# A change to a kernel

A Trainium2 kernel in Tile for eight cores. Each change is traced through the code before it is run; then its result is given, and at the end why.

## The inputs

From the reference program:

~~~python
kernel_name = 'mk_recurrent_d1_jaxref_r8_84aeb4'
~~~

The reference program's inputs, by name, type and shape, before any split over the cores:

~~~text
L0_attn_hidden_states: bfloat16 [4, 512, 512]
L0_attn_W_in: bfloat16 [2048, 512]
L0_attn_conv_w: bfloat16 [1024, 4]
L0_attn_conv_b: bfloat16 [1024]
L0_attn_Wx: bfloat16 [64, 1024]
L0_attn_dt_ln_w: bfloat16 [32]
L0_attn_b_ln_w: bfloat16 [16]
L0_attn_c_ln_w: bfloat16 [16]
L0_attn_Wdt: bfloat16 [1024, 32]
L0_attn_dt_bias: bfloat16 [1024]
L0_attn_A: bfloat16 [1024, 16]
L0_attn_D_param: bfloat16 [1024]
L0_attn_W_out: bfloat16 [512, 1024]
L0_ffn_w_gate: bfloat16 [1376, 512]
L0_ffn_w_up: bfloat16 [1376, 512]
L0_ffn_w_down: bfloat16 [512, 1376]
~~~

## The kernel

This version passes the check below.

~~~python
from concourse import mybir
import concourse.bass as bass
from concourse.libnrt import CoreAddress, get_dma_mask_from_physical
from concourse.replica_groups import logical_to_physical_core_id
AF = mybir.ActivationFunctionType
ALU = mybir.AluOpType
AX = mybir.AxisListType
BF = mybir.dt.bfloat16
F32 = mybir.dt.float32
POOL = mybir.EngineType.Pool
ACT = mybir.EngineType.Activation
G8 = [list(range(8))]
T = 512
H = 512
N = 16
R = 32
DJ = 4
IT = 6
CHUNKS = [(0, 128), (128, 256), (384, 128)]
UGS = [(0, 128), (128, 256), (384, 128)]
EXP_SET = "natural_log_exp_and_others"
SILU_SET = "silu_and_others"
def input_shard_spec():
    return {
        "L0_attn_hidden_states": (("core_a", "core_b"), None, None),
        "L0_attn_conv_w": ("hbm", None),
        "L0_attn_conv_b": ("hbm",),
        "L0_attn_Wx": (None, "hbm"),
        "L0_attn_Wdt": ("hbm", None),
        "L0_attn_dt_bias": ("hbm",),
        "L0_attn_A": ("hbm", None),
        "L0_attn_D_param": ("hbm",),
        "L0_attn_W_out": (None, "hbm"),
        "L0_ffn_w_gate": ("hbm", None),
        "L0_ffn_w_up": ("hbm", None),
        "L0_ffn_w_down": (None, "hbm"),
    }
def _route(arm, r):
    core = arm.logical - arm.logical % 8 + r
    phys = logical_to_physical_core_id(core, arm.node_id_4)
    dst = CoreAddress.from_physical(phys)
    mask = get_dma_mask_from_physical(arm.pa.phys, phys)
    return dict(pid=dst.pnc, routing_id=dst.rid, dma_engine_mask=mask)
def _incs(arm, src, dst):
    base = arm.logical - arm.logical % 8
    a = logical_to_physical_core_id(base + src, arm.node_id_4)
    b = logical_to_physical_core_id(base + dst, arm.node_id_4)
    return bin(get_dma_mask_from_physical(a, b)).count("1")
def kernel(tc, ins, outs):
    nc = tc.nc
    out = outs[0]
    g = {k.replace("L0_attn_", "").replace("L0_ffn_", ""): v for k, v in ins.items()}
    x_d = g["hidden_states"]
    NC_ = len(CHUNKS)
    with (
        tc.sbuf_pool(name="const", bufs=1) as cp,
        tc.sbuf_pool(name="work", bufs=2) as wp,
        tc.sbuf_pool(name="alias", bufs=1) as ap_,
        tc.sbuf_pool(name="hq", bufs=3) as hq,
        tc.psum_pool(name="psb", bufs=2) as psb,
        tc.psum_pool(name="psm", bufs=2) as psm,
        tc.psum_pool(name="psf", bufs=1) as psf,
        tc.psum_pool(name="psy", bufs=1) as psy,
        tc.tile_pool(name="dram", bufs=1, space=bass.MemoryType.DRAM) as dp,
        tc.manual_schedule(engines={ACT}),
    ):
        def C(shape, dt, name):
            return cp.tile(shape, dt, name=name)
        x_sb = ap_.tile([128, 4, H], BF, name="x_sb", tag="a1")
        xv = x_d[0, :, :].rearrange("(b p) h -> p b h", p=128)
        nc.scalar.dma_start(out=x_sb[:, 0, :], in_=xv[:, 0, :])
        nc.scalar.dma_start(out=x_sb[:, 1, :], in_=xv[:, 1, :])
        nc.scalar.preload_act_table_set(EXP_SET)
        nc.scalar.dma_start(out=x_sb[:, 2:4, :], in_=xv[:, 2:4, :])
        def vec4(name, w):
            t = C([128, 4, w], BF, name + "_sb")
            nc.sync.dma_start(out=t[:], in_=g[name][:, :].rearrange("(j p) n -> p j n", p=128))
            return t
        pid = nc.sync.partition_id()
        p = nc.sync.snap(pid % 2)
        wuT = ap_.tile([128, 4, 512], BF, name="wuT", tag="a2")
        wgT = C([128, 4, 512], BF, "wgT")
        wxT = C([128, 4, 64], BF, "wxT")
        woT = C([128, 4, 512], BF, "woT")
        fgT = C([128, 4, 688], BF, "fgT")
        fuT = C([128, 4, 688], BF, "fuT")
        fdT = C([128, IT, 512], BF, "fdT")
        Win = g["W_in"]
        convw_b = vec4("conv_w", 4)
        nc.sync.dma_start_transpose(out=wuT[:], in_=Win[bass.ds(p * 512, 512), :])
        nc.sync.dma_start_transpose(out=wxT[:], in_=g["Wx"][:, :])
        rows = C([1, 512], BF, "rows")
        nc.sync.dma_start(out=rows[:], in_=g["conv_b"][:].rearrange("(o n) -> o n", o=1))
        wdt_b = vec4("Wdt", R)
        wdtT = C([33, 4, 128], BF, "wdtT")
        nc.sync.dma_start(out=wdtT[32:33, :, :], in_=g["dt_bias"][:].rearrange("(o j n) -> o j n", o=1, j=4))
        lnw = C([128, 64], BF, "lnw")
        for nm, o, w in (("dt_ln_w", 0, 32), ("b_ln_w", 32, 16), ("c_ln_w", 48, 16)):
            nc.sync.dma_start(
                out=lnw[:, o:o + w],
                in_=g[nm][:].rearrange("(o n) -> o n", o=1).to_broadcast([128, w]))
        A_b = vec4("A", N)
        D_b = C([128, 4], BF, "D_b")
        nc.sync.dma_start(out=D_b[:], in_=g["D_param"][:].rearrange("(j p) -> p j", p=128))
        xo = C([128, 4, 256], BF, "xo")
        ident = C([128, 128], BF, "ident")
        nc.gpsimd.memset(ident[:], 0.0)
        nc.gpsimd.affine_select(
            out=ident[:], in_=ident[:], compare_op=ALU.not_equal, fill=1.0, base=0,
            pattern=[[-1, 128]], channel_multiplier=1)
        eps5 = C([128, 1], F32, "eps5")
        nc.gpsimd.memset(eps5[:], 1e-5)
        mhalf = C([128, 8], F32, "mhalf")
        nc.gpsimd.memset(mhalf[:], -0.5)
        rinv = C([128, 3], F32, "rinv")
        nc.gpsimd.memset(rinv[:], 1.0 / 16)
        nc.gpsimd.memset(rinv[:, 0:1], 1.0 / 32)
        ones = C([1, 512], BF, "ones")
        nc.gpsimd.memset(ones[:], 1.0)
        uraw = C([128, 4, 3 + T], BF, "uraw")
        nc.gpsimd.memset(uraw[:, :, 0:3], 0.0)
        NA = 6
        LA = 4
        idx16 = C([128, 128, N], BF, "idx16")
        nc.gpsimd.tensor_copy(idx16[:], ident[:].rearrange("p (t o) -> p t o", o=1).to_broadcast([128, 128, N]))
        a_bufs = []
        for i in range(NA):
            t = C([128, 1024], F32, f"abuf{i}")
            tl = CHUNKS[0][1]
            nc.gpsimd.memset(t[:].rearrange("p (n t) -> p n t", t=tl)[:, :, 0:1], 0.0)
            a_bufs.append(t)
        zcol = C([128, 8], F32, "zcol")
        nc.gpsimd.memset(zcol[:], 0.0)
        gath = C([128, 8, 4, 256], BF, "gath")
        last_memset = nc.gpsimd.memset(gath[:].rearrange("p a b c -> p (a b c)").bitcast(F32), 0.0)
        cw_f = C([128, 4, 4], F32, "cw_f")
        nc.vector.tensor_copy(cw_f[:], convw_b[:])
        dconv = ap_.tile([128, 4, 4, 128], BF, name="dconv", tag="a3")
        dD = C([128, 4, 128], BF, "dD")
        A_f = C([128, 4, N], F32, "A_f")
        D_f = C([128, 4], F32, "D_f")
        xnT = C([128, 4, T], BF, "xnT")
        st = C([128, 4, 6], F32, "st")
        mv = C([128, 4, 2], F32, "mv")
        rs = C([128, 4], F32, "rs")
        xn = x_sb
        u = C([128, 4, T], BF, "u")
        gs = C([128, 4, T], BF, "gs")
        fga = C([128, IT, T], BF, "fga")
        delta = C([128, 4, T], F32, "delta")
        diagB = C([128, 4, 128, N], BF, "diagB")
        duT = C([128, 4, 512], BF, "duT")
        Cbc = C([128, N, T], BF, "Cbc")
        ssm_s = C([128, 4, 64], F32, "ssm_s")
        ssm_r = C([128, 4, 64], F32, "ssm_r")
        s_r = C([128, 4, 256], BF, "s_r")
        f_r = C([128, 4, 256], BF, "f_r")
        gsil = C([128, 4, 256], BF, "gsil")
        act = fga
        p0 = C([128, 4, N], BF, "p0")
        a0 = C([128, 4, N], F32, "a0")
        ct_d = dp.tile([N, T], BF, name="ct_d")
        def ln_stage(bl):
            for b in bl:
                nc.vector.bn_stats(st[:, b, :], x_sb[:, b, :])
                nc.vector.bn_aggr(mv[:, b, :], st[:, b, :])
            b0, b1 = bl[0], bl[-1] + 1
            nc.scalar.activation(rs[:, b0:b1], mv[:, b0:b1, 1], AF.Ln, bias=eps5[:])
            nc.scalar.activation(rs[:, b0:b1], rs[:, b0:b1], AF.Exp, scale=-0.5)
            for b in bl:
                nc.vector.tensor_scalar(
                    xn[:, b, :], x_sb[:, b, :], mv[:, b, 0:1], rs[:, b:b + 1],
                    ALU.subtract, ALU.mult)
                pt = psm.tile([128, 4, 128], BF, name="pt", tag="mm")
                for k in range(4):
                    nc.tensor.transpose(pt[:, k, :], xn[:, b, k * 128:(k + 1) * 128], ident[:])
                nc.vector.tensor_copy(xnT[:, :, b * 128:(b + 1) * 128], pt[:])
        def u_stage(t0, tl):
            w = 4 if tl == 128 else 2
            def tile_():
                return psb.tile([128, w, 1024 // w], F32, name="pu", tag="pb")
            for j0 in range(0, 4, w):
                pu = tile_()
                for jj in range(w):
                    j = j0 + jj
                    for k in range(4):
                        nc.tensor.matmul(pu[:, jj, 0:tl], wuT[:, k, j * 128:(j + 1) * 128],
                                         xnT[:, k, t0:t0 + tl], start=k == 0, stop=k == 3)
                nc.vector.tensor_copy(uraw[:, j0:j0 + w, 3 + t0:3 + t0 + tl], pu[:, :, 0:tl])
            for j0 in range(0, 4, w):
                pc = tile_()
                for jj in range(w):
                    j = j0 + jj
                    for k in range(4):
                        nc.tensor.matmul(pc[:, jj, 0:tl], dconv[:, j, k, :],
                                         uraw[:, j, t0 + k:t0 + k + tl], start=k == 0, stop=False)
                    nc.tensor.matmul(pc[:, jj, 0:tl], rows[0:1, j * 128:(j + 1) * 128],
                                     ones[:, 0:tl], start=False, stop=True)
                nc.scalar.activation(u[:, j0:j0 + w, t0:t0 + tl], pc[:, :, 0:tl], AF.Silu)
        fst = {}
        lazy = {}
        def fsb():
            if "f" not in lazy:
                lazy["f"] = ap_.tile([128, 2, 4, 256], BF, name="f_sb", tag="a2")
            return lazy["f"]
        def ssb():
            if "s" not in lazy:
                lazy["s"] = ap_.tile([128, 2, 4, 256], BF, name="s_sb", tag="a3")
            return lazy["s"]
        def u2_mm(t0):
            pu = psf.tile([128, 4, 128], F32, name="pu2", tag="ff")
            for j in range(4):
                for k in range(4):
                    nc.tensor.matmul(pu[:, j, :], wuT[:, k, j * 128:(j + 1) * 128],
                                     xnT[:, k, t0:t0 + 128], start=k == 0, stop=k == 3)
            fst[0] = pu
        def u2_ev(t0):
            nc.scalar.copy(uraw[:, :, 3 + t0:3 + t0 + 128], fst[0][:])
        def conv2_mm(t0):
            pc = psf.tile([128, 4, 128], F32, name="pc2", tag="ff")
            for j in range(4):
                for k in range(4):
                    nc.tensor.matmul(pc[:, j, :], dconv[:, j, k, :],
                                     uraw[:, j, t0 + k:t0 + k + 128], start=k == 0, stop=False)
                nc.tensor.matmul(pc[:, j, :], rows[0:1, j * 128:(j + 1) * 128],
                                 ones[:, 0:128], start=False, stop=True)
            fst[0] = pc
        def conv2_ev(t0):
            nc.scalar.copy(u[:, :, t0:t0 + 128], fst[0][:])
        def ssm_mm(t0, tl):
            nb = tl // 128
            pss = psm.tile([128, 4, 64], F32, name="pss", tag="mm")
            for bb in range(nb):
                for j in range(4):
                    nc.tensor.matmul(pss[:, bb, :], u[:, j, t0 + bb * 128:t0 + (bb + 1) * 128],
                                     wxT[:, j, :], start=j == 0, stop=j == 3)
            b0 = t0 // 128
            nc.vector.tensor_copy(ssm_s[:, b0:b0 + nb, :], pss[:, 0:nb, :])
        def gate_mm(j):
            pg = psf.tile([128, T], F32, name="pg", tag="ff")
            for k in range(4):
                nc.tensor.matmul(pg[:], wgT[:, k, j * 128:(j + 1) * 128], xnT[:, k, :], start=k == 0, stop=k == 3)
            fst[0] = pg
        def gate_ev(j):
            nc.scalar.copy(gs[:, j, :], fst[0][:])
        nst = {}
        def norm_a(c):
            t0, tl = CHUNKS[c]
            b0, nb = t0 // 128, tl // 128
            sm = wp.tile([128, nb, 64], F32, name="sm", tag=f"sm{nb}")
            nc.vector.tensor_add(sm[:], ssm_s[:, b0:b0 + nb, :], ssm_r[:, b0:b0 + nb, :])
            sq = wp.tile([128, nb, 64], F32, name="sq", tag=f"sq{nb}")
            nc.vector.tensor_mul(sq[:], sm[:], sm[:])
            ss = wp.tile([128, nb, 3], F32, name="ss", tag=f"ss{nb}")
            nc.vector.reduce_sum(ss[:, :, 0:1], sq[:, :, 0:32], axis=AX.X)
            nc.vector.reduce_sum(ss[:, :, 1:3], sq[:, :, 32:64].rearrange("p b (g n) -> p b g n", g=2), axis=AX.X)
            nc.vector.tensor_mul(ss[:], ss[:], rinv[:].rearrange("p (o g) -> p o g", o=1).to_broadcast([128, nb, 3]))
            nc.vector.tensor_scalar(ss[:], ss[:], 1e-6, None, ALU.add)
            rr = wp.tile([128, nb, 3], F32, name="rr", tag=f"rr{nb}")
            nc.gpsimd.tensor_tensor(rr[:].rearrange("p b g -> p (b g)"), ss[:].rearrange("p b g -> p (b g)"),
                                    mhalf[:, 0:3 * nb], ALU.pow)
            sw = wp.tile([128, nb, 64], F32, name="sw", tag=f"sw{nb}")
            nc.vector.tensor_mul(sw[:], sm[:], lnw[:].rearrange("p (o g) -> p o g", o=1).to_broadcast([128, nb, 64]))
            nbt = wp.tile([128, nb, 96], BF, name="nb", tag=f"nb{nb}")
            nc.gpsimd.memset(nbt[:, :, 32:64], 1.0)
            nc.vector.tensor_mul(nbt[:, :, 0:32], sw[:, :, 0:32], rr[:, :, 0:1].to_broadcast([128, nb, 32]))
            nc.vector.tensor_mul(nbt[:, :, 64:96].rearrange("p b (g n) -> p b g n", g=2),
                                 sw[:, :, 32:64].rearrange("p b (g n) -> p b g n", g=2),
                                 rr[:, :, 1:3].rearrange("p b (g o) -> p b g o", o=1).to_broadcast([128, nb, 2, 16]))
            ptn = psm.tile([96, nb, 128], BF, name="ptn", tag="mm")
            for bb in range(nb):
                nc.tensor.transpose(ptn[:, bb, :], nbt[:, bb, :], ident[:])
            smT = wp.tile([96, tl], BF, name="smT", tag=f"smT{nb}")
            nc.vector.tensor_copy(smT[:], ptn[:].rearrange("p b t -> p (b t)"))
            nc.sync.dma_start(out=ct_d[:, t0:t0 + tl], in_=smT[80:96, :])
            for h in range(2):
                nc.sync.dma_start(
                    out=Cbc[:, h * 8:h * 8 + 8, t0:t0 + tl],
                    in_=ct_d[h * 8:h * 8 + 8, t0:t0 + tl].rearrange("(o n) t -> o n t", o=1).to_broadcast([128, 8, tl]))
            nst[c] = (nbt, smT)
        def mk_diag(c, bb):
            t0, tl = CHUNKS[c]
            nbt, _ = nst[c]
            nc.vector.tensor_tensor(
                diagB[:, t0 // 128 + bb, :, :], idx16[:],
                nbt[:, bb, 64:80].rearrange("p (o n) -> p o n", o=1).to_broadcast([128, 128, N]),
                ALU.mult)
        zst = {}
        y2 = ap_.tile([128, 4, T], BF, name="y2", tag="a1")
        def nb_z(c, j0):
            t0, tl = CHUNKS[c]
            w = 2 if c == 0 else 512 // tl
            _, smT = nst[c]
            pz = psm.tile([128, w, tl], F32, name="pz", tag="mm")
            for jj in range(w):
                nc.tensor.matmul(pz[:, jj, :], wdtT[:, j0 + jj, :], smT[0:33, :], start=True, stop=True)
            zt = wp.tile([128, 512], F32, name="zt", tag="zt")[:, 0:w * tl].rearrange("p (w t) -> p w t", w=w)
            nc.vector.tensor_scalar(zt, pz[:], 40.0, None, ALU.min)
            zst[c, j0] = (pz, zt)
        def nb_sp(c, j0):
            pz, zt = zst[c, j0]
            nc.scalar.activation(zt, zt, AF.Exp)
            nc.scalar.activation(zt, zt, AF.Ln, bias=1.0)
        def nb_du(c, j0):
            t0, tl = CHUNKS[c]
            w = 2 if c == 0 else 512 // tl
            js = slice(j0, j0 + w)
            pz, zt = zst[c, j0]
            nc.vector.tensor_tensor(delta[:, js, t0:t0 + tl], zt, pz[:], ALU.max)
            du = wp.tile([128, 512], BF, name="du", tag="du")[:, 0:w * tl].rearrange("p (w t) -> p w t", w=w)
            nc.vector.tensor_mul(du, delta[:, js, t0:t0 + tl], u[:, js, t0:t0 + tl])
            zst[c, j0] = du
        def nb_T(c, j0):
            t0, tl = CHUNKS[c]
            w, nb = (2 if c == 0 else 512 // tl), tl // 128
            du = zst[c, j0]
            ptd = psm.tile([128, nb, w, 128], BF, name="ptd", tag="mm")
            for b2 in range(nb):
                for jj in range(w):
                    nc.tensor.transpose(ptd[:, b2, jj, :], du[:, jj, b2 * 128:(b2 + 1) * 128], ident[:])
            zst[c, j0] = ptd
        def nb_ev(c, j0):
            t0, tl = CHUNKS[c]
            b0, w, nb = t0 // 128, (2 if c == 0 else 512 // tl), tl // 128
            ptd = zst[c, j0]
            nc.scalar.copy(duT[:, b0:b0 + nb, j0 * 128:(j0 + w) * 128],
                           ptd[:].rearrange("p b j t -> p b (j t)"))
        def a0_mul(c):
            t0, tl = CHUNKS[c]
            nc.vector.tensor_tensor(a0[:], A_f[:], delta[:, :, t0:t0 + 1].to_broadcast([128, 4, N]), ALU.mult)
        def a0_exp(c):
            nc.scalar.activation(a0[:], a0[:], AF.Exp)
        lay = [CHUNKS[0][1]] * NA
        pyt = psy.tile([128, 512], F32, name="pyt")
        order = [(c, j, gr) for c, (t0, tl) in enumerate(CHUNKS) for j in range(4) for gr in range(N * tl // 1024)]
        ngrp = len(order)
        first = {c: order.index((c, 0, 0)) for c in range(NC_)}
        first[NC_] = ngrp
        pbs, hs, qs = {}, {}, {}
        def gparams(gi):
            c, j, gr = order[gi]
            t0, tl = CHUNKS[c]
            G = 1024 // tl
            return c, j, gr, t0, tl, G, gr * G
        def g_exps(gi):
            c, j, gr, t0, tl, G, n0 = gparams(gi)
            k = gi % NA
            at = a_bufs[k][:].rearrange("p (n t) -> p n t", t=tl)
            if lay[k] != tl:
                lay[k] = tl
                nc.scalar.activation(at[:, :, 0:1], zcol[:, 0:G].rearrange("p (g o) -> p g o", o=1), AF.Copy)
            for i in range(G):
                nc.scalar.activation(at[:, i, 1:tl], delta[:, j, t0 + 1:t0 + tl], AF.Exp,
                                     scale=A_f[:, j, n0 + i:n0 + i + 1])
        def g_b(gi):
            c, j, gr, t0, tl, G, n0 = gparams(gi)
            b0, nb = t0 // 128, tl // 128
            pb = psb.tile([128, G, tl], F32, name="pb", tag="pb")
            per = 512 // tl
            for np_ in range(2):
                s0 = np_ * per
                for bb in range(nb):
                    nc.tensor.matmul(
                        pb[:, s0:s0 + per, bb * 128:(bb + 1) * 128],
                        duT[:, b0 + bb, j * 128:(j + 1) * 128],
                        diagB[:, b0 + bb, :, n0 + s0:n0 + s0 + per].rearrange("p t n -> p n t"),
                        start=True, stop=True)
                if c > 0:
                    nc.tensor.matmul(pb[:, s0:s0 + per, 0], ident[:],
                                     p0[:, j, n0 + s0:n0 + s0 + per],
                                     start=False, stop=True, skip_group_check=True)
            pbs[gi] = pb
        def g_scan(gi):
            c, j, gr, t0, tl, G, n0 = gparams(gi)
            h = hq.tile([128, G, tl], BF, name="h", tag="h")
            nc.vector.tensor_tensor_scan(
                h[:].rearrange("p n t -> p (n t)"), a_bufs[gi % NA][:],
                pbs.pop(gi)[:].rearrange("p n t -> p (n t)"), 0.0, ALU.mult, ALU.add)
            hs[gi] = h
        def g_carry(gi):
            c, j, gr, t0, tl, G, n0 = gparams(gi)
            if c + 1 < NC_:
                nc.gpsimd.tensor_copy(p0[:, j, n0:n0 + G], hs[gi][:, :, tl - 1])
        def g_q(gi, eng):
            c, j, gr, t0, tl, G, n0 = gparams(gi)
            q = hq.tile([128, G, tl], BF, name="q", tag="q")
            h = hs.pop(gi)
            qs[gi] = q
            return eng.tensor_tensor(q[:], h[:], Cbc[:, n0:n0 + G, t0:t0 + tl], ALU.mult)
        def py_of(gi):
            c, j, gr, t0, tl, G, n0 = gparams(gi)
            return pyt[:, (j % 2) * 256:(j % 2) * 256 + tl]
        def g_sum(gi):
            c, j, gr, t0, tl, G, n0 = gparams(gi)
            py = py_of(gi)
            if gr == 0:
                nc.tensor.matmul(py, dD[:, j, :], u[:, j, t0:t0 + tl], start=True, stop=False)
            q = qs.pop(gi)
            for i in range(G):
                nc.tensor.matmul(py, ident[:], q[:, i, :], start=False, stop=n0 + i == N - 1)
        def g_y(gi):
            c, j, gr, t0, tl, G, n0 = gparams(gi)
            if n0 + G == N:
                ys = y2[:, j, t0:t0 + tl]
                if c == NC_ - 1:
                    nc.vector.tensor_mul(ys, py_of(gi), gs[:, j, t0:t0 + tl])
                else:
                    nc.scalar.copy(ys, py_of(gi))
        def carry(c, j):
            nc.gpsimd.tensor_tensor(p0[:, j, :], p0[:, j, :], a0[:, j, :], ALU.mult)
        def gating(c):
            t0, tl = CHUNKS[c]
            if c != NC_ - 1:
                nc.vector.tensor_mul(y2[:, :, t0:t0 + tl], y2[:, :, t0:t0 + tl], gs[:, :, t0:t0 + tl])
        ost = {}
        def op_mm(b, j0, j1):
            if j0 == 0:
                ost[b] = psm.tile([128, 512], F32, name="po", tag="mm")
            for j in range(j0, j1):
                nc.tensor.matmul(ost[b][:], y2[:, j, b * 128:(b + 1) * 128], woT[:, j, :],
                                 start=j == 0, stop=j == 3)
        def op_ev(b):
            nc.scalar.copy(ssb()[:, :, b, :], ost.pop(b)[:].rearrange("p (f h) -> p f h", f=2))
        def ffn_gate(it):
            i0 = it * 128 if it < 5 else 560
            pg = psf.tile([128, T], F32, name="fg", tag="ff")
            for k in range(4):
                nc.tensor.matmul(pg[:], fgT[:, k, i0:i0 + 128], xnT[:, k, :], start=k == 0, stop=k == 3)
            fst[0] = pg
        def ffn_gate_ev(it):
            nc.scalar.copy(fga[:, it, :], fst[0][:])
        def silus():
            nc.scalar.preload_act_table_set(SILU_SET)
            t0, tl = UGS[-1]
            nc.scalar.activation(u[:, :, t0:T], u[:, :, t0:T], AF.Silu)
            nc.scalar.activation(gs[:], gs[:], AF.Silu)
            for hh in range(2):
                s = slice(hh * 3, hh * 3 + 3)
                nc.scalar.activation(fga[:, s, :], fga[:, s, :], AF.Silu)
            nc.scalar.preload_act_table_set(EXP_SET)
        def ffn_up(it):
            i0 = it * 128 if it < 5 else 560
            pu = psf.tile([128, T], F32, name="fu", tag="ff")
            for k in range(4):
                nc.tensor.matmul(pu[:], fuT[:, k, i0:i0 + 128], xnT[:, k, :], start=k == 0, stop=k == 3)
            fst[0] = pu
        def ffn_up_ev(it):
            nc.vector.tensor_mul(act[:, it, :], fst[0][:], fga[:, it, :])
        def ffn_down(b):
            pd = psf.tile([128, 512], F32, name="pd", tag="ff")
            for it in range(IT):
                nc.tensor.matmul(pd[:], act[:, it, b * 128:(b + 1) * 128], fdT[:, it, :],
                                 start=it == 0, stop=it == IT - 1)
            fst[0] = pd
        def ffn_down_ev(b):
            nc.scalar.copy(fsb()[:, :, b, :], fst[0][:].rearrange("p (f h) -> p f h", f=2))
        def send_peer(cc, dst, src, sem):
            for arm in tc.SwitchCoreId([POOL], n=128):
                me = arm.logical % 8
                cc.remote_dma(dst, src, remote_sem=cc.sems[sem], **_route(arm, me ^ 1))
            cc.wait_inc(cc.sems[sem], 16, acquire=[dst], expected_ns=1500)
        def late_weights():
            nc.sync.dma_start_transpose(out=wgT[:], in_=Win[bass.ds(p * 512 + 1024, 512), :])
            nc.sync.dma_start_transpose(out=fgT[:], in_=g["w_gate"][:, :])
            nc.sync.dma_start_transpose(out=fuT[:], in_=g["w_up"][:, :])
            for half in range(2):
                o0 = p * 256 if half == 0 else 256 - p * 256
                nc.sync.dma_start_transpose(
                    out=fdT[:, 0:5, half * 256:(half + 1) * 256],
                    in_=g["w_down"][bass.ds(o0, 256), 0:640])
                nc.sync.dma_start_transpose(
                    out=fdT[:, 5:6, half * 256:(half + 1) * 256],
                    in_=g["w_down"][bass.ds(o0, 256), 560:688])
                nc.sync.dma_start_transpose(
                    out=woT[:, :, half * 256:(half + 1) * 256],
                    in_=g["W_out"][bass.ds(o0, 256), :])
            nc.gpsimd.memset(fdT[0:80, 5, :], 0.0)
            nc.sync.dma_start(
                out=xo[:], in_=x_d[0, :, bass.ds(p * 256, 256)].rearrange("(b p) h -> p b h", p=128))
        warm = psf.tile([128, 512], F32, name="warm", tag="ff")
        for i in range(52):
            nc.tensor.matmul(warm[:, 0:128], ident[:], ident[:], start=True, stop=True)
        nbu = UGS[0][1] // 128
        ln_stage(list(range(nbu)))
        for j in range(4):
            for k in range(4):
                if j < 3:
                    nc.vector.tensor_scalar(dconv[:, j, k, :], ident[:], cw_f[:, j, k:k + 1], None, ALU.mult)
                else:
                    nc.scalar.mul(dconv[:, j, k, :], ident[:], cw_f[:, j, k:k + 1])
        for b in range(nbu, 4):
            ln_stage([b])
        nc.scalar.preload_act_table_set(SILU_SET)
        def pin(ins, behind):
            tc.add_manual_dep(ins, behind.ins.name, mybir.DependencyInfo(
                mybir.DependencyClass.NoSync, mybir.DependencyReason.DATA), reason="order")
        b1, b2 = nbu, UGS[-1][0] // 128
        with tc.collective(replica_groups=G8, alternate_barrier_sems=True, shared_outs=[ssm_r[:]], sems=2) as cc:
            pin(cc.barrier_signals[0], last_memset)
            u_stage(*UGS[0])
            ssm_mm(*UGS[0])
            send_peer(cc, ssm_r[:, 0:b1, :], ssm_s[:, 0:b1, :], 0)
            ptw = psm.tile([128, 4, 128], BF, name="ptw", tag="mm")
            for j in range(4):
                nc.tensor.transpose(ptw[0:32, j, :], wdt_b[:, j, :], ident[:])
            nc.vector.tensor_copy(wdtT[0:32, :, :], ptw[0:32, :, :])
            norm_a(0)
            u_stage(*UGS[1])
            ssm_mm(*UGS[1])
            send_peer(cc, ssm_r[:, b1:b2, :], ssm_s[:, b1:b2, :], 1)
        late_weights()
        nc.vector.tensor_copy(A_f[:], A_b[:])
        nc.vector.tensor_copy(D_f[:], D_b[:])
        for j in range(4):
            nc.vector.tensor_scalar(dD[:, j, :], ident[:], D_f[:, j:j + 1], None, ALU.mult)
        nc.scalar.preload_act_table_set(EXP_SET)
        for j0 in (0, 2):
            nb_z(0, j0)
        for j0 in (0, 2):
            nb_sp(0, j0)
        for j0 in (0, 2):
            nb_du(0, j0)
            nb_T(0, j0)
            nb_ev(0, j0)
            if j0 == 0:
                mk_diag(0, 0)
        pre, post = {}, {}
        def P(i, f, *a):
            pre.setdefault(i, []).append((f, a))
        def Q(i, f, *a):
            post.setdefault(i, []).append((f, a))
        def run(d, i):
            for f, a in d.pop(i, []):
                f(*a)
        def slot(i, g_end=ngrp):
            run(pre, i)
            if 0 <= i - 2 < ngrp:
                g_sum(i - 2)
            if 0 <= i - 3 < ngrp:
                g_y(i - 3)
            if i + 1 < ngrp:
                g_b(i + 1)
            if i + LA < ngrp:
                g_exps(i + LA)
            if i < ngrp:
                g_scan(i)
            r = None
            if 0 <= i - 1 < ngrp:
                g_carry(i - 1)
                r = g_q(i - 1, nc.gpsimd)
            run(post, i)
            return r
        t2 = UGS[-1][0]
        for a_, i in ((0, 0), (2, 1)):
            Q(i, nb_z, 1, a_)
            P(i + 1, nb_sp, 1, a_)
            Q(i + 1 + (a_ > 0), nb_du, 1, a_)
            Q(i + 2 + (a_ > 0), nb_T, 1, a_)
            P(i + 3 + (a_ > 0), nb_ev, 1, a_)
        Q(3, a0_mul, 1)
        P(5, a0_exp, 1)
        Q(4, mk_diag, 1, 0)
        Q(5, mk_diag, 1, 1)
        Q(2, u2_mm, t2)
        P(3, u2_ev, t2)
        Q(3, conv2_mm, t2)
        P(4, conv2_ev, t2)
        for j in range(4):
            Q(4 + j, gate_mm, j)
            P(5 + j, gate_ev, j)
        for it in range(IT):
            Q(8 + it, ffn_gate, it)
            P(9 + it, ffn_gate_ev, it)
        S2 = 14
        P(S2, silus)
        Q(S2 + 1, ssm_mm, *UGS[-1])
        for it in range(IT):
            Q(S2 + 1 + it, ffn_up, it)
            Q(S2 + 2 + it, ffn_up_ev, it)
        for b in range(4):
            Q(S2 + 8 + b, ffn_down, b)
            P(S2 + 9 + b, ffn_down_ev, b)
        Q(first[1] - 2, carry, 1, 0)
        man = tc.manual_schedule(engines={POOL, mybir.EngineType.PE, mybir.EngineType.DVE})
        with man:
            g_b(0)
            for gi in range(LA):
                g_exps(gi)
            norm_a(1)
            for gi in range(7):
                slot(gi)
            lastq = slot(7)
            with tc.collective(replica_groups=G8, alternate_barrier_sems=True, shared_outs=[s_r[:], f_r[:], gath[:], ssm_r[:, 3:4, :]], sems=2 + 2 * NC_) as cc:
                def f_exchange():
                    send_peer(cc, f_r[:], fsb()[:, 1, :, :], 0)
                def f_sum():
                    nc.vector.tensor_add(gsil[:], fsb()[:, 0, :, :], f_r[:])
                def f_silu():
                    nc.scalar.preload_act_table_set(SILU_SET)
                    nc.scalar.activation(gsil[:], gsil[:], AF.Silu)
                def s_send(c):
                    t0, tl = CHUNKS[c]
                    bs = slice(t0 // 128, (t0 + tl) // 128)
                    send_peer(cc, s_r[:, bs, :], ssb()[:, 1, bs, :], 2 + c)
                def comb(c):
                    t0, tl = CHUNKS[c]
                    bs = slice(t0 // 128, (t0 + tl) // 128)
                    nbk = tl // 128
                    t1 = wp.tile([128, nbk, 256], BF, name="t1", tag=f"t1{nbk}")
                    nc.vector.tensor_add(t1[:], ssb()[:, 0, bs, :], s_r[:, bs, :])
                    nc.vector.tensor_mul(t1[:], t1[:], gsil[:, bs, :])
                    nc.vector.tensor_add(gath[:, 0, bs, :], t1[:], xo[:, bs, :])
                def gsend(c):
                    t0, tl = CHUNKS[c]
                    bs = slice(t0 // 128, (t0 + tl) // 128)
                    for arm in tc.SwitchCoreId([POOL], n=128):
                        me = arm.logical % 8
                        if me != 0:
                            cc.remote_dma(gath[:, me, bs, :],
                                          gath[:, 0, bs, :], remote_sem=cc.sems[2 + NC_ + c], **_route(arm, 0))
                        else:
                            n = sum(_incs(arm, r, 0) for r in range(1, 8))
                            cc.wait_inc(cc.sems[2 + NC_ + c], n, acquire=[gath[:, 1:8, bs, :]], expected_ns=3000)
                    ov = out[:, t0:t0 + tl, :].rearrange("b (k p) (f h) -> p b f k h", p=128, f=2)
                    if tl == 128:
                        for h in range(4):
                            (nc.scalar if c == NC_ - 1 and h % 2 else nc.sync).dma_start(
                                out=out[h, t0:t0 + 128, :].rearrange("p (f h) -> p f h", f=2),
                                in_=gath[:, 2 * h:2 * h + 2, t0 // 128, :])
                    else:
                        for r in range(8):
                            nc.sync.dma_start(out=ov[:, r // 2, r % 2, :, :], in_=gath[:, r, bs, :])
                def ssm_last():
                    send_peer(cc, ssm_r[:, 3:4, :], ssm_s[:, 3:4, :], 1)
                Q(S2 + 2, ssm_last)
                Q(S2 + 4, norm_a, 2)
                Q(S2 + 4, mk_diag, 2, 0)
                Q(S2 + 4, nb_z, 2, 0)
                P(S2 + 5, nb_sp, 2, 0)
                Q(S2 + 5, nb_du, 2, 0)
                Q(S2 + 5, a0_mul, 2)
                Q(S2 + 6, nb_T, 2, 0)
                P(S2 + 7, nb_ev, 2, 0)
                P(S2 + 7, a0_exp, 2)
                for c in range(1, NC_):
                    gpj = N * CHUNKS[c][1] // 1024
                    for j in range(4):
                        if first[c] + j * gpj - 2 >= 8:
                            Q(first[c] + j * gpj - 2, carry, c, j)
                Q(S2 + 2, gating, 0)
                Q(S2 + 3, op_mm, 0, 0, 4)
                P(S2 + 4, op_ev, 0)
                Q(S2 + 5, s_send, 0)
                Q(S2 + 12, f_exchange)
                Q(S2 + 13, f_sum)
                P(S2 + 15, f_silu)
                e1 = first[2]
                Q(e1 + 2, gating, 1)
                Q(e1 + 3, op_mm, 1, 0, 4)
                P(e1 + 4, op_ev, 1)
                Q(e1 + 4, op_mm, 2, 0, 4)
                P(e1 + 5, op_ev, 2)
                Q(e1 + 5, s_send, 1)
                Q(S2 + 15, comb, 0)
                Q(S2 + 16, gsend, 0)
                for gi in range(8, ngrp):
                    slot(gi)
                g_q(ngrp - 1, nc.vector)
                g_y(ngrp - 3)
                g_sum(ngrp - 2)
                op_mm(3, 0, 3)
                g_sum(ngrp - 1)
                g_y(ngrp - 1)
                op_mm(3, 3, 4)
                op_ev(3)
                s_send(2)
                comb(1)
                gsend(1)
                comb(2)
                gsend(2)
~~~

## The check

Each version is built for the chip and then run in the instruction-level simulator with its race detector on. The run must end, and the outputs must be finite and agree with the reference within bounds. A version can fail by a data race, a semaphore race, a deadlock, NaN or inf, wrong values, a read of memory that it has not written, or a refusal by the build. The simulator fills memory that was never written with NaN and refuses most reads of bytes that still belong to an earlier tile. Tile gives a tile its slot at its first write; tiles of one tag take their slots in the order in which the code first writes them, while other ready work may be reordered; a deadlock over slots is found when the kernel is built. The race detector takes semaphore waits and drains, with what follows from them, as order. Queue order serves between TensorE's matmuls and transposes, except in the row-tile case below; on another engine it does not order a compute instruction's write after an earlier compute instruction's read, whatever the distance. It also counts as data races, when nothing orders them, two engines on one PSUM bank and 32-partition quadrant, reads included; two matmuls from different row tiles of one tiling mode into one bank and quadrant; and two Pool instructions in which different Q7 cores both read or both write the same 16 partitions, the cores being counted from each operand's start partition. A wait on an engine's compute instruction covers its earlier compute instructions. Most reads of SBUF or PSUM bytes last written under another tensor's name are refused, padding included.

## Change 1, to the kernel above

~~~diff
--- before.py
+++ after.py
@@ -69,6 +69,8 @@
         x_sb = ap_.tile([128, 4, H], BF, name="x_sb", tag="a1")
         xv = x_d[0, :, :].rearrange("(b p) h -> p b h", p=128)
         nc.scalar.dma_start(out=x_sb[:, 0, :], in_=xv[:, 0, :])
+        convw_b = C([128, 4, 4], BF, "convw_b")
+        nc.scalar.dma_start(out=convw_b[:], in_=g["conv_w"][:, :].rearrange("(j p) n -> p j n", p=128))
         nc.scalar.dma_start(out=x_sb[:, 1, :], in_=xv[:, 1, :])
         nc.scalar.preload_act_table_set(EXP_SET)
         nc.scalar.dma_start(out=x_sb[:, 2:4, :], in_=xv[:, 2:4, :])
@@ -86,7 +88,6 @@
         fuT = C([128, 4, 688], BF, "fuT")
         fdT = C([128, IT, 512], BF, "fdT")
         Win = g["W_in"]
-        convw_b = vec4("conv_w", 4)
         nc.sync.dma_start_transpose(out=wuT[:], in_=Win[bass.ds(p * 512, 512), :])
         nc.sync.dma_start_transpose(out=wxT[:], in_=g["Wx"][:, :])
         rows = C([1, 512], BF, "rows")
@@ -134,7 +135,6 @@
         gath = C([128, 8, 4, 256], BF, "gath")
         last_memset = nc.gpsimd.memset(gath[:].rearrange("p a b c -> p (a b c)").bitcast(F32), 0.0)
         cw_f = C([128, 4, 4], F32, "cw_f")
-        nc.vector.tensor_copy(cw_f[:], convw_b[:])
         dconv = ap_.tile([128, 4, 4, 128], BF, name="dconv", tag="a3")
         dD = C([128, 4, 128], BF, "dD")
         A_f = C([128, 4, N], F32, "A_f")
@@ -160,43 +160,46 @@
         p0 = C([128, 4, N], BF, "p0")
         a0 = C([128, 4, N], F32, "a0")
         ct_d = dp.tile([N, T], BF, name="ct_d")
-        def ln_stage(bl):
-            for b in bl:
-                nc.vector.bn_stats(st[:, b, :], x_sb[:, b, :])
-                nc.vector.bn_aggr(mv[:, b, :], st[:, b, :])
-            b0, b1 = bl[0], bl[-1] + 1
-            nc.scalar.activation(rs[:, b0:b1], mv[:, b0:b1, 1], AF.Ln, bias=eps5[:])
-            nc.scalar.activation(rs[:, b0:b1], rs[:, b0:b1], AF.Exp, scale=-0.5)
-            for b in bl:
-                nc.vector.tensor_scalar(
-                    xn[:, b, :], x_sb[:, b, :], mv[:, b, 0:1], rs[:, b:b + 1],
-                    ALU.subtract, ALU.mult)
-                pt = psm.tile([128, 4, 128], BF, name="pt", tag="mm")
+        def ln_a(b):
+            nc.vector.bn_stats(st[:, b, :], x_sb[:, b, :])
+            nc.vector.bn_aggr(mv[:, b, :], st[:, b, :])
+            nc.scalar.activation(rs[:, b:b + 1], mv[:, b, 1:2], AF.Ln, bias=eps5[:])
+            nc.scalar.activation(rs[:, b:b + 1], rs[:, b:b + 1], AF.Exp, scale=-0.5)
+        lst = {}
+        def ln_x(b):
+            nc.vector.tensor_scalar(
+                xn[:, b, :], x_sb[:, b, :], mv[:, b, 0:1], rs[:, b:b + 1],
+                ALU.subtract, ALU.mult)
+        def ln_t(b):
+            pt = psm.tile([128, 4, 128], BF, name="pt", tag="mm")
+            for k in range(4):
+                nc.tensor.transpose(pt[:, k, :], xn[:, b, k * 128:(k + 1) * 128], ident[:])
+            lst[b] = pt
+        def ln_e(b):
+            nc.vector.tensor_copy(xnT[:, :, b * 128:(b + 1) * 128], lst[b][:])
+        def u_mm(t0, tl, j0):
+            w = 4 if tl == 128 else 2
+            pu = psb.tile([128, w, 1024 // w], F32, name="pu", tag="pb")
+            for jj in range(w):
+                j = j0 + jj
                 for k in range(4):
-                    nc.tensor.transpose(pt[:, k, :], xn[:, b, k * 128:(k + 1) * 128], ident[:])
-                nc.vector.tensor_copy(xnT[:, :, b * 128:(b + 1) * 128], pt[:])
-        def u_stage(t0, tl):
+                    nc.tensor.matmul(pu[:, jj, 0:tl], wuT[:, k, j * 128:(j + 1) * 128],
+                                     xnT[:, k, t0:t0 + tl], start=k == 0, stop=k == 3)
+            lst["u", j0] = pu
+        def u_ev(t0, tl, j0):
             w = 4 if tl == 128 else 2
-            def tile_():
-                return psb.tile([128, w, 1024 // w], F32, name="pu", tag="pb")
-            for j0 in range(0, 4, w):
-                pu = tile_()
-                for jj in range(w):
-                    j = j0 + jj
-                    for k in range(4):
-                        nc.tensor.matmul(pu[:, jj, 0:tl], wuT[:, k, j * 128:(j + 1) * 128],
-                                         xnT[:, k, t0:t0 + tl], start=k == 0, stop=k == 3)
-                nc.vector.tensor_copy(uraw[:, j0:j0 + w, 3 + t0:3 + t0 + tl], pu[:, :, 0:tl])
-            for j0 in range(0, 4, w):
-                pc = tile_()
-                for jj in range(w):
-                    j = j0 + jj
-                    for k in range(4):
-                        nc.tensor.matmul(pc[:, jj, 0:tl], dconv[:, j, k, :],
-                                         uraw[:, j, t0 + k:t0 + k + tl], start=k == 0, stop=False)
-                    nc.tensor.matmul(pc[:, jj, 0:tl], rows[0:1, j * 128:(j + 1) * 128],
-                                     ones[:, 0:tl], start=False, stop=True)
-                nc.scalar.activation(u[:, j0:j0 + w, t0:t0 + tl], pc[:, :, 0:tl], AF.Silu)
+            nc.vector.tensor_copy(uraw[:, j0:j0 + w, 3 + t0:3 + t0 + tl], lst["u", j0][:, :, 0:tl])
+        def c_mm(t0, tl, j0):
+            w = 4 if tl == 128 else 2
+            pc = psb.tile([128, w, 1024 // w], F32, name="pu", tag="pb")
+            for jj in range(w):
+                j = j0 + jj
+                for k in range(4):
+                    nc.tensor.matmul(pc[:, jj, 0:tl], dconv[:, j, k, :],
+                                     uraw[:, j, t0 + k:t0 + k + tl], start=k == 0, stop=False)
+                nc.tensor.matmul(pc[:, jj, 0:tl], rows[0:1, j * 128:(j + 1) * 128],
+                                 ones[:, 0:tl], start=False, stop=True)
+            nc.scalar.activation(u[:, j0:j0 + w, t0:t0 + tl], pc[:, :, 0:tl], AF.Silu)
         fst = {}
         lazy = {}
         def fsb():
@@ -477,45 +480,66 @@
             nc.gpsimd.memset(fdT[0:80, 5, :], 0.0)
             nc.sync.dma_start(
                 out=xo[:], in_=x_d[0, :, bass.ds(p * 256, 256)].rearrange("(b p) h -> p b h", p=128))
+        def pin(ins, behind):
+            tc.add_manual_dep(ins, behind.ins.name, mybir.DependencyInfo(
+                mybir.DependencyClass.NoSync, mybir.DependencyReason.DATA), reason="order")
+        def dconv_v(j):
+            for k in range(4):
+                nc.vector.tensor_scalar(dconv[:, j, k, :], ident[:], cw_f[:, j, k:k + 1], None, ALU.mult)
+        b1, b2 = UGS[0][1] // 128, UGS[-1][0] // 128
+        early = tc.manual_schedule(engines={mybir.EngineType.PE, mybir.EngineType.DVE})
+        early.__enter__()
         warm = psf.tile([128, 512], F32, name="warm", tag="ff")
         for i in range(52):
             nc.tensor.matmul(warm[:, 0:128], ident[:], ident[:], start=True, stop=True)
-        nbu = UGS[0][1] // 128
-        ln_stage(list(range(nbu)))
-        for j in range(4):
-            for k in range(4):
-                if j < 3:
-                    nc.vector.tensor_scalar(dconv[:, j, k, :], ident[:], cw_f[:, j, k:k + 1], None, ALU.mult)
-                else:
-                    nc.scalar.mul(dconv[:, j, k, :], ident[:], cw_f[:, j, k:k + 1])
-        for b in range(nbu, 4):
-            ln_stage([b])
+        ln_a(0)
+        nc.vector.tensor_copy(cw_f[:], convw_b[:])
+        dconv_v(0)
+        for k in range(4):
+            nc.scalar.mul(dconv[:, 3, k, :], ident[:], cw_f[:, 3, k:k + 1])
+        ln_x(0)
+        ln_t(0)
+        dconv_v(1)
+        ln_e(0)
+        ln_a(1)
+        u_mm(*UGS[0], 0)
+        dconv_v(2)
+        ln_x(1)
+        ln_t(1)
+        ln_a(2)
+        u_ev(*UGS[0], 0)
+        ln_e(1)
+        ln_x(2)
+        ln_a(3)
         nc.scalar.preload_act_table_set(SILU_SET)
-        def pin(ins, behind):
-            tc.add_manual_dep(ins, behind.ins.name, mybir.DependencyInfo(
-                mybir.DependencyClass.NoSync, mybir.DependencyReason.DATA), reason="order")
-        b1, b2 = nbu, UGS[-1][0] // 128
         with tc.collective(replica_groups=G8, alternate_barrier_sems=True, shared_outs=[ssm_r[:]], sems=2) as cc:
             pin(cc.barrier_signals[0], last_memset)
-            u_stage(*UGS[0])
+            c_mm(*UGS[0], 0)
+            ln_t(2)
+            ln_e(2)
+            ln_x(3)
             ssm_mm(*UGS[0])
             send_peer(cc, ssm_r[:, 0:b1, :], ssm_s[:, 0:b1, :], 0)
+            u_mm(*UGS[1], 0)
+            u_ev(*UGS[1], 0)
+            u_mm(*UGS[1], 2)
+            u_ev(*UGS[1], 2)
+            ln_t(3)
+            ln_e(3)
             ptw = psm.tile([128, 4, 128], BF, name="ptw", tag="mm")
             for j in range(4):
                 nc.tensor.transpose(ptw[0:32, j, :], wdt_b[:, j, :], ident[:])
             nc.vector.tensor_copy(wdtT[0:32, :, :], ptw[0:32, :, :])
+            nc.vector.tensor_copy(A_f[:], A_b[:])
+            c_mm(*UGS[1], 0)
             norm_a(0)
-            u_stage(*UGS[1])
+            nb_z(0, 0)
+            nb_z(0, 2)
+            c_mm(*UGS[1], 2)
+            nc.scalar.preload_act_table_set(EXP_SET)
             ssm_mm(*UGS[1])
             send_peer(cc, ssm_r[:, b1:b2, :], ssm_s[:, b1:b2, :], 1)
         late_weights()
-        nc.vector.tensor_copy(A_f[:], A_b[:])
-        nc.vector.tensor_copy(D_f[:], D_b[:])
-        for j in range(4):
-            nc.vector.tensor_scalar(dD[:, j, :], ident[:], D_f[:, j:j + 1], None, ALU.mult)
-        nc.scalar.preload_act_table_set(EXP_SET)
-        for j0 in (0, 2):
-            nb_z(0, j0)
         for j0 in (0, 2):
             nb_sp(0, j0)
         for j0 in (0, 2):
@@ -524,6 +548,10 @@
             nb_ev(0, j0)
             if j0 == 0:
                 mk_diag(0, 0)
+        nc.vector.tensor_copy(D_f[:], D_b[:])
+        for j in range(4):
+            nc.vector.tensor_scalar(dD[:, j, :], ident[:], D_f[:, j:j + 1], None, ALU.mult)
+        early.__exit__(None, None, None)
         pre, post = {}, {}
         def P(i, f, *a):
             pre.setdefault(i, []).append((f, a))
@@ -661,20 +689,20 @@
                 Q(e1 + 4, op_mm, 2, 0, 4)
                 P(e1 + 5, op_ev, 2)
                 Q(e1 + 5, s_send, 1)
+                Q(e1 + 6, comb, 1)
+                Q(e1 + 7, gsend, 1)
                 Q(S2 + 15, comb, 0)
                 Q(S2 + 16, gsend, 0)
                 for gi in range(8, ngrp):
                     slot(gi)
                 g_q(ngrp - 1, nc.vector)
                 g_y(ngrp - 3)
+                op_mm(3, 0, 3)
                 g_sum(ngrp - 2)
-                op_mm(3, 0, 3)
                 g_sum(ngrp - 1)
                 g_y(ngrp - 1)
                 op_mm(3, 3, 4)
                 op_ev(3)
                 s_send(2)
-                comb(1)
-                gsend(1)
                 comb(2)
                 gsend(2)
~~~

### Trace

1. The diff, hunk by hunk.
 - `convw_b` becomes a const tile `[128,4,4]` BF loaded from the ACT queue; the `vec4("conv_w", 4)` load on sync goes.
 - The `cw_f` copy leaves the setup and reappears after `ln_a(0)`.
 - `ln_stage` becomes `ln_a`, `ln_x`, `ln_t`, `ln_e` (`st`, `mv`, `rs`, `xn`, `xnT`, psm tag "mm"). `u_stage` becomes `u_mm`, `u_ev`, `c_mm` (psb tag "pb").
 - A manual schedule `early` over PE and DVE opens before `warm` and closes after the `dD` loop. All `dconv` j=3 work stays on ACT.
 - Inside the first collective the pieces are interleaved. `A_f`, `nb_z(0, 0)`, `nb_z(0, 2)` and the EXP preload move in front of `ssm_mm(*UGS[1])`.
 - `D_f` and `dD` move behind the `nb_du`/`nb_T`/`nb_ev` loop.
 - `comb(1)` and `gsend(1)` move from the tail to slots e1+6 and e1+7; `op_mm(3, 0, 3)` moves ahead of `g_sum(ngrp - 2)`.

2. New names. `C` is defined above the new use, and `g` is built before it. `convw_b` is written by its DMA before the `cw_f` copy reads it under that name. `mv[:, b, 1:2]` and `rs[:, b:b + 1]` are both [128,1]. The keys `lst[b]` and `lst["u", j0]` do not clash, and `lst["u", 0]` is read by `u_ev` before the second group overwrites it. Operands are legal.

3. PSUM space. psb: `pu` is [128,4,256] or [128,2,512] F32, 4096 bytes, two banks, times 2 bufs = 4 banks. psm: 2 banks. psf 1, psy 1. The total is 8 of 8, and with `bufs=2` "mm" has exactly two slots.

4. Tag "pb" in the early region. First writes in code order: u_mm group 0 (slot 0), c_mm group 0 (slot 1), u_mm(128,256,j0=0) (slot 0, freed by `u_ev(*UGS[0], 0)`), u_mm j0=2 (slot 1, freed by the ACT Silu), c_mm j0=0 (slot 0, freed by the second `u_ev`), c_mm j0=2 (slot 1). Every release stands earlier in DVE or ACT order than the need. No cycle here.

5. Does the conv read written columns? Group 0 reads `uraw` columns 0..130: 0..2 by the Pool memset, 3..130 by `u_ev`. Group 1 reads 128..386: 131..386 by the second and third `u_ev`, 128..130 by the first. `xnT` columns 128..383 come from `ln_e(1)` and `ln_e(2)`, both before `u_mm(*UGS[1], 0)`. All `dconv` parts are written by then: 0, 1, 2 on DVE, 3 on ACT.

6. Tag "mm" in the early region, first writes in code order:
 - 1 `pt` b=0, freed by `ln_e(0)`.
 - 2 `pt` b=1, freed by `ln_e(1)`.
 - 3 `pt` b=2, freed by `ln_e(2)`.
 - 4 `pss` of group 0, freed by its `tensor_copy` into `ssm_s`.
 - 5 `pt` b=3, freed by `ln_e(3)`.
 - 6 `ptw`, freed by the `wdtT` copy.
 - 7 `ptn` in `norm_a(0)`, freed by the `smT` copy.
 - 8 `pz` of `nb_z(0, 0)`.
 - 9 `pz` of `nb_z(0, 2)`.
 - 10 `pss` of `ssm_mm(*UGS[1])`.
 Tiles 1 to 7 each have their last reader on DVE before the DVE work of the tile two places on. `pz` number 8 takes the slot of `ptw`, number 9 that of `ptn`.

7. When are 8 and 9 released? `nb_z` stores them: `zst[c, j0] = (pz, zt)`. The min in `nb_z` is not the last reader. `nb_du` reads them again: `nc.vector.tensor_tensor(delta[:, js, t0:t0 + tl], zt, pz[:], ALU.max)`. That call stands in the loop after `late_weights()`, behind the whole collective block.

8. What does tile 10 need? `pss = psm.tile([128, 4, 64], F32, name="pss", tag="mm")` gets its slot at the first matmul. Both slots hold live `pz` tiles, so that matmul waits for `nb_du(0, 0)` to read tile 8. In DVE order the copy in `ssm_mm`, `nc.vector.tensor_copy(ssm_s[:, b0:b0 + nb, :], pss[:, 0:nb, :])`, comes before `nb_du(0, 0)`. Both stand inside `early`, whose engines are PE and DVE, so DVE keeps code order. The copy waits for the `pss` matmuls; these wait for a slot; the slot waits for `nb_du(0, 0)`; that stands on DVE behind the copy. The cycle closes.

9. Could something break the cycle? Could `nb_du` overtake the copy? Only if DVE were free to reorder; in the version before, this stretch had only ACT in manual order, and both `nb_z` came after `ssm_mm(*UGS[1])`. Could a third slot exist? `tc.psum_pool(name="psm", bufs=2)` says two. Could `pss` reuse a `pz` early? Tile's release depends on all accessors, the max included. ACT's `nb_sp` touches only `zt` and frees nothing. Tile 10 cannot be placed.

10. Pool in the same stretch: the second `send_peer` needs `ssm_s[:, 1:3, :]`, which the blocked copy writes, so it never starts either. The first exchange depends on `ssm_s` block 0 only, which is written by tile 4's copy, so it is not part of the cycle.

11. The tail. 8 + 16 + 8 = 32 groups, e1 = 24. `s_send(1)` is at slot 29, `comb(1)` post slot 30, `gsend(1)` post slot 31. `f_silu` runs before slot 29 on ACT, so `gsil` is ready. Core 0's wait in `gsend(1)` needs the other cores' `comb(1)`, which need their peers' `s_send(1)` and `f_exchange`, already issued before core 0 waits; no cross-core cycle.

12. `op_mm(3, 0, 3)` reads `y2` j=0..2 for chunk 2. j=2 ends in group 29, whose `g_y(ngrp - 3)` stands before it, and whose `g_sum(29)` ran in slot 31. `g_sum(30)` writes the other half of `pyt` after that DVE read; Tile serialises the same bank. Sound.

13. Weighing. The tail move and the split layer norm hold up. The fault is the placement of the two `nb_z` calls before `ssm_mm(*UGS[1])` under DVE program order, with two "mm" slots held by two live `pz`. It does not depend on timing, and such slot cycles are found when the kernel is built, so it is met before any run. The forecast is a deadlock over the "mm" slots.

Verdict before the run: it deadlocks (chance of passing: 4 in 100).

### Result

The version deadlocked.

~~~text
concourse.bass_interp.DeadlockException: Deadlock detected!
Tile pss_598 (needed by I-599, InstMatmult from kernel.py::238) is waiting for a slot of tag 'mm' of pool 'psm' (bufs=2); all of that tag's slots are held by pz_575, pz_580.
If the tiles on a line above must be live at the same time, raise bufs= for their tag or give some of them another tag.
Core 0, ins I-600, InstMatmult from kernel.py::238 deadlocked waiting for instruction I-599, InstMatmult from kernel.py::238 to start in instruction I-600
Core 0, ins I-601, InstMatmult from kernel.py::238 deadlocked waiting for instruction I-600, InstMatmult from kernel.py::238 to start in instruction I-601
Core 0, ins I-606, InstMatmult from kernel.py::238 deadlocked waiting for instruction I-605, InstMatmult from kernels/tile_own_8
~~~

## Trying a fix

Steps 7 and 8 found this fault. The message's pss_598 is the tile of ssm_mm(*UGS[1]), needed by I-599; its holders pz_575 and pz_580 are the two nb_z tiles in tag 'mm' with bufs=2. The repair must allocate pss before both pz tiles.

~~~diff
--- before.py
+++ after.py
@@ -534,9 +534,9 @@
             c_mm(*UGS[1], 0)
             norm_a(0)
-            nb_z(0, 0)
-            nb_z(0, 2)
             c_mm(*UGS[1], 2)
             nc.scalar.preload_act_table_set(EXP_SET)
             ssm_mm(*UGS[1])
+            nb_z(0, 0)
+            nb_z(0, 2)
             send_peer(cc, ssm_r[:, b1:b2, :], ssm_s[:, b1:b2, :], 1)
         late_weights()
~~~

The tag order becomes ptn, pss, pz, pz, ptd, ptd. Each of the first two is released by a DVE copy ahead of the min that needs its successor, and each pz by an nb_du ahead of the nb_T that needs its slot. PSUM stays at eight banks, and nb_z still stands before the second exchange. The remaining risk is a fault in the new early order or in the moved tail that the build deadlock hid; steps 11 and 12 hold. Chance of passing: 86 in 100.

The patched version passed the check.

The run confirms that with `pss` first written ahead of both `pz` tiles the build finds no slot cycle, and that the rest passes; the patched version was not run on a chip. The patch cures the fault, giving up only the two `nb_z` calls ahead of `c_mm(*UGS[1], 2)` and `ssm_mm(*UGS[1])`. "The repair must allocate pss before both pz tiles" is too strong: by the code, `pss` between them would take the slot of `ptn`. "steps 11 and 12 hold" is right for step 12 and for step 11's conclusion only; two of step 11's statements are mended below.

## Why change 1 failed

The rule comes from the check's text: tiles of one tag are first written in code order, and a deadlock over slots is found when the kernel is built. A slot is released only after the last access to its tile, here a read.

In the first kernel two things protected these lines: `nb_z` came after `ssm_mm(*UGS[1])`, and DVE was not yet in manual order there.

On a chip. The build stops while the instructions are being ordered, so no program exists and nothing reaches a chip.

The trace in hindsight. The decisive steps are 6 to 8. Step 9 rightly found no third slot.

Step 11 has two slips, neither bearing on the outcome. "`f_silu` runs before slot 29" is loose: `P(S2 + 15, f_silu)` is 14 + 15 = 29, so it is issued at the head of slot 29, ahead of that slot's post list. "already issued before core 0 waits" is false: `wait_inc` here holds no engine, and nothing orders peers' sends before it; later accesses to its `acquire` buffers wait.

The patched version keeps the moved tail and the split layer norm and passes with them, so neither holds a fault that the check finds.

To carry over. When a change moves a tile's first write ahead of another tile of the same tag, or fixes an engine's order, count the live holders against `bufs`. If they fill it, check that the last access to the holder whose slot is needed does not stand behind work that needs the new tile.
